# A change to a kernel

A Trainium2 kernel in raw Bass. Each change is traced through the code before it is run; then its result is given, and at the end why.

## The inputs

The reference program's inputs, by name, type and shape:

~~~text
x: float32 [64, 128, 128]
ctx_512: float32 [64, 77, 64]
L0_attn_W_in: float32 [512, 128]
L0_attn_b_in: float32 [512]
L0_attn_W_x: float32 [40, 256]
L0_attn_b_x: float32 [40]
L0_attn_W_dt: float32 [256, 8]
L0_attn_b_dt: float32 [256]
L0_attn_A_log: float32 [256, 16]
L0_attn_D: float32 [256]
L0_attn_W_out: float32 [128, 256]
L0_attn_b_out: float32 [128]
L0_xattn_ln1_g: float32 [128]
L0_xattn_ln1_b: float32 [128]
L0_xattn_ln2_g: float32 [128]
L0_xattn_ln2_b: float32 [128]
L0_xattn_a1_wq: float32 [16, 128, 32]
L0_xattn_a1_wk: float32 [16, 128, 32]
L0_xattn_a1_wv: float32 [16, 128, 32]
L0_xattn_a1_li1_w: float32 [512, 128]
L0_xattn_a1_li1_b: float32 [128]
L0_xattn_a1_lnx_g: float32 [128]
L0_xattn_a1_lnx_b: float32 [128]
L0_xattn_a1_lny_g: float32 [128]
L0_xattn_a1_lny_b: float32 [128]
L0_xattn_a1_ln3_g: float32 [128]
L0_xattn_a1_ln3_b: float32 [128]
L0_xattn_a1_li2_w: float32 [128, 512]
L0_xattn_a1_li2_b: float32 [512]
L0_xattn_a1_li3_w: float32 [512, 128]
L0_xattn_a1_li3_b: float32 [128]
L0_xattn_a2_wq: float32 [16, 128, 32]
L0_xattn_a2_wk: float32 [16, 64, 32]
L0_xattn_a2_wv: float32 [16, 64, 32]
L0_xattn_a2_li1_w: float32 [512, 128]
L0_xattn_a2_li1_b: float32 [128]
L0_xattn_a2_lnx_g: float32 [128]
L0_xattn_a2_lnx_b: float32 [128]
L0_xattn_a2_lny_g: float32 [64]
L0_xattn_a2_lny_b: float32 [64]
L0_xattn_a2_ln3_g: float32 [128]
L0_xattn_a2_ln3_b: float32 [128]
L0_xattn_a2_li2_w: float32 [128, 512]
L0_xattn_a2_li2_b: float32 [512]
L0_xattn_a2_li3_w: float32 [512, 128]
L0_xattn_a2_li3_b: float32 [128]
L0_ffn_W_r: float32 [128, 128]
L0_ffn_W_k: float32 [128, 128]
L0_ffn_W_v: float32 [128, 128]
L0_ffn_mu_r: float32 [128]
L0_ffn_mu_k: float32 [128]
L1_attn_q1_w: float32 [128, 128]
L1_attn_k1_w: float32 [128, 128]
L1_attn_k2_w: float32 [128, 128]
L1_attn_gw_w: float32 [1, 8]
L1_attn_sw_w: float32 [1, 8]
L1_attn_c_proj_w: float32 [128, 128]
L1_xattn_Wq: float32 [128, 128]
L1_xattn_bq: float32 [128]
L1_xattn_Wk: float32 [64, 128]
L1_xattn_bk: float32 [128]
L1_xattn_Wv: float32 [64, 128]
L1_xattn_bv: float32 [128]
L1_xattn_Wo: float32 [128, 128]
L1_xattn_bo: float32 [128]
L1_ffn_centroids: float32 [8, 128]
L1_ffn_gamma: float32 [8, 128]
L1_ffn_beta: float32 [8, 128]
L1_ffn_W1: float32 [8, 512, 128]
L1_ffn_b1: float32 [8, 512]
L1_ffn_W2: float32 [8, 128, 512]
L1_ffn_b2: float32 [8, 128]
~~~

## The kernel

This version passes the check below. Parts that the changes do not touch are left out, as marked.

~~~python
from contextlib import ExitStack
import numpy as np
import concourse.bass as bass
from concourse import mybir
F32 = mybir.dt.float32
BF16 = mybir.dt.bfloat16
I32 = mybir.dt.int32
U32 = mybir.dt.uint32
ALU = mybir.AluOpType
ACT = mybir.ActivationFunctionType
AX = mybir.AxisListType
T = 128
C = 128
P = 128
GROUP = 4
GT = GROUP * T
EPS = 1e-5
def needed(count):
    return not (isinstance(count, int) and count <= 0)
# ... lines 20 to 32 left out
class Phase:
# ... lines 34 to 38 left out
    def sb(self, name, shape, dt=F32):
        return self.stack.enter_context(self.nc.sbuf_tensor(f"{self.name}_{name}", shape, dt))
    def bank(self, name):
        return self.stack.enter_context(self.nc.psum_tensor(f"{self.name}_{name}", [P, 512], F32))
# ... lines 43 to 55 left out
        self.at, self.n, self.parts = {}, 0, []
# ... lines 57 to 59 left out
        self.at[name] = (self.n, a.shape)
# ... lines 61 to 64 left out
        for (at, shape), a in zip(self.at.values(), self.parts):
# ... lines 66 to 68 left out
        at, (rows, cols) = self.at[name]
# ... lines 70 to 82 left out
    for b in range(GROUP):
        op = dve.tensor_scalar(dst(b), src(b), mv[:, b, 0:1], rstd[:, b:b + 1], ALU.subtract, ALU.mult)
    return op
def ssm_phase(nc, env, name, wd, w):
    X, XB, XC, NG = env["X"], env["XB"], env["XC"], env["NG"]
    N = 16
    U = 8
    UNIT = 4 * GT
    QUADS = 4 * NG
    PJ, N_ACT, DT, YS = 10, 9, 5, 1
    PAIRS = U // 2
    VEC = 2 * GROUP
    SETUP = 5
    cdram = env["c_rows"]
    with Phase(nc, name) as ph:
        wt, loaded = env["weights"][name]
        V = lambda k: w.view(wt, k)
        ident, w_in, b_in, w_x, b_x, w_dt, a_log, d_skip, w_out, bor, block32 = (V(k) for k in (
            "ident", "w_in", "b_in", "w_x", "b_x", "w_dt", "a_log", "d_skip", "w_out", "bor", "block32"))
        RX = w_x.shape[1] // 2
        STEP = slice(32, 41)
        INPUT = slice(64, 80)
        xT = ph.sb("xT", [P, 2, GT])
        xi = ph.sb("xi", [P, 2, 2, GT])
        zs = ph.sb("zs", [P, 2, 2, GT])
        dbc = ph.sb("dbc", [80, GT])
        Bt = ph.sb("Bt", [P, GROUP * N])
        spl = ph.sb("spl", [P, 2, GT])
        delta = ph.sb("delta", [P, 2, 2, GT])
        dx = ph.sb("dx", [P, 2, GT])
        dxT = ph.sb("dxT", [P, 2, 2, GROUP, P])
        nega = ph.sb("nega", [P, 2 * N])
        skip = ph.sb("skip", [P, 2, P])
        dA = ph.sb("dA", [P, 2, UNIT])
        yg = ph.sb("yg", [P, 2, GT])
        xr = ph.sb("xr", [P, GROUP, C])
        r = ph.sb("r", [P, GROUP, C])
        stats = ph.sb("stats", [P, GROUP, 6])
        mv = ph.sb("mv", [P, GROUP, 2])
        rstd = ph.sb("rstd", [P, GROUP])
        shift = ph.sb("shift", [P, GROUP])
        power = ph.sb("power", [P, GROUP])
        next_stats = ph.sb("next_stats", [P, 2, GROUP, 6])
        next_mv = ph.sb("next_mv", [P, 2, GROUP, 2])
        next_rstd = ph.sb("next_rstd", [P, 2, GROUP])
        next_shift = ph.sb("next_shift", [P, 2, GROUP])
        db = ph.stack.enter_context(nc.psum_tensor(f"{name}_db", [P, UNIT], F32))
        hC2 = ph.sb("hC2", [P, 32, T])
        y_pair = ph.stack.enter_context(nc.psum_tensor(f"{name}_y", [P, 2, GT], F32))
        yp = [y_pair[:, i, :] for i in range(2)]
        pair = ph.stack.enter_context(nc.psum_tensor(f"{name}_pj", [P, 2, GT], F32))
        pj = [pair[:, i, :] for i in range(2)]
        (x_in, setup, power_set, proj_mm, proj_read, c_out, dt_ready, dx_ready, diag_ready,
         dA_ready, dB_mm, h_ready, hC_dve, hC_pool, y_mm, y_step, out_mm, xr_ready, r_ready, vec, pool_step,
         x_out) = (ph.sem(k) for k in (
             "x_in", "setup", "power_set", "proj_mm", "proj_read", "c_out", "dt_ready", "dx_ready",
             "diag_ready", "dA_ready", "dB_mm", "h_ready", "hC_dve", "hC_pool", "y_mm", "y_step",
             "out_mm", "xr_ready", "r_ready", "vec", "pool_step", "x_out"))
        xT_in = [ph.sem(f"xT_in{i}") for i in range(2)]
        c_in = [ph.sem(f"c_in{i}") for i in range(2)]
        mark, cleared = ph.sem("mark"), ph.sem("cleared")
        next_vec, next_step, next_normed = (ph.sem(k) for k in ("next_vec", "next_step", "next_normed"))
        block = ph.block()
        def c_there(eng, g, nq):
            eng.wait_ge(c_in[nq % 2], g * 32 + 16 * (nq // 2) + 16)
        def chunked(ap):
            return ap.rearrange("p (b c t) -> p b c t", b=GROUP, c=4)
        def by_chunk(ap):
            return ap.rearrange("p (c b t) -> p b c t", c=4, b=GROUP)
        def diag(slot, c):
            return XB[:, 16 * slot + 4 * c:16 * slot + 4 * c + 4, :]
        def c_wide(q, k):
            return XB[:, 32 + 16 * (q % 2) + 4 * k:32 + 16 * (q % 2) + 4 * k + 4, :]
        def states(p):
            return XC[:, 16 * (p % 2):16 * (p % 2) + 16, :]
        def weighted(p):
            tile, at = (XC, 32 + 16 * (p % 2)) if p % 4 < 2 else (hC2, 16 * (p % 2))
            return tile[:, at:at + 16, :]
        def quarters():
            for r in range(2):
# ... lines 163 to 171 stand in the diff
                return None
            return u, (p - lag) % U, g if p >= lag else g - 1
        def there(g):
            return not (isinstance(g, int) and not 0 <= g < NG)
        def run(eng, head, step, ahead=None):
            for p in range(U):
                head(0, 0, p)
            if ahead:
                ahead()
            step(0, 0)
            with eng.Fori(1, NG - 2, 2) as g:
                step(g, 1)
                step(g + 1, 0)
            step(NG - 1, 1)
            step(NG, 0)
        def more(g):
            return not (isinstance(g, int) and g >= NG - 1)
        @block.sync
        def _(sp):
            sp.dma_start(wt[:, :], wd).then_inc(loaded, 16)
            sp.dma_start(xT[:, 0, :], env["xT"][:, 0:GT]).then_inc(xT_in[0], 16)
            sp.dma_start(xT[:, 1, :], env["xT"][:, GT:2 * GT]).then_inc(xT_in[1], 16)
            for g in range(4):
                quarter = slice(g * NG, (g + 1) * NG)
                sp.dma_start(X[:, quarter, :], env["x"][:, quarter, :]).then_inc(x_in, 16)
            ahead, ahead_loaded, ahead_in_dram = env["next"][name]
            sp.dma_start(ahead[:, :], ahead_in_dram).then_inc(ahead_loaded, 16)
            def fetch(g, slot):
                sp.wait_ge(proj_mm, (g - 2) * PJ + 8)
                sp.dma_start(xT[:, slot, :], env["xT"][:, bass.ds(g * GT, GT)]).then_inc(xT_in[slot], 16)
            def c_put(g, slot):
                sp.wait_ge(proj_read, g * N_ACT + 3)
                sp.dma_start(cdram[slot], dbc[0:N, :]).then_inc(c_out, 16)
                sp.wait_ge(c_out, g * 16 + 16)
            def c_get(g, slot, nq):
                if needed(2 * (4 * g + nq) - 2):
                    sp.wait_ge(hC_pool, 2 * (4 * g + nq) - 2)
                    sp.wait_ge(hC_dve, 2 * (4 * g + nq) - 2)
                sp.dma_start(XB[:, 32 + 16 * (nq % 2):48 + 16 * (nq % 2), :],
                             bcast(cdram[slot].rearrange("n (b t) -> (n b) t", b=GROUP)[16 * nq:16 * nq + 16, :], 0, P))\
                    .then_inc(c_in[nq % 2], 16)
            def step(g, slot):
                for nq in (1, 2, 3):
                    c_get(g, slot, nq)
                if more(g):
                    c_put(g + 1, 1 - slot)
                    c_get(g + 1, 1 - slot, 0)
            c_put(0, 0)
            c_get(0, 0, 0)
            step(0, 0)
            with sp.Fori(1, NG - 2, 2) as g:
                fetch(g + 1, 0)
                step(g, 1)
                fetch(g + 2, 1)
                step(g + 1, 0)
            step(NG - 1, 1)
        @block.tensor
        def _(pe):
            pe.wait_ge(cleared, 1)
            for _ in range(2):
                pe.matmul(pj[1][:, :], dA[:, 0, 0:P], dA[:, 0, 0:GT])
            pe.wait_ge(loaded, 16)
            pe.wait_ge(setup, SETUP)
            def head(g, slot, p):
                at = g * N_ACT
                if p == 0:
                    pe.wait_ge(xT_in[slot], 8 * (g - slot) + 16)
                    for j in range(2):
                        if needed(at - 1 + j):
                            pe.wait_ge(proj_read, at - 1 + j)
                        pe.matmul(pj[j][:, :], w_in[:, j * P:(j + 1) * P], xT[:, slot, :]).then_inc(proj_mm, 1)
                if p == 1:
                    pe.wait_ge(proj_read, at + 2)
                    pe.matmul(pj[0][0:RX, :], w_x[:, 0:RX], xi[:, slot, 0, :], start=True, stop=False)
                    pe.matmul(pj[0][0:RX, :], w_x[:, RX:2 * RX], xi[:, slot, 1, :], start=False, stop=True)\
                        .then_inc(proj_mm, 1)
                if p == 2:
                    pe.wait_ge(proj_read, at + 4)
                    pe.sem_inc(mark, 1)
                    for c in range(4):
                        mm = pe.transpose(pj[1][:, c * N:(c + 1) * N], dbc[INPUT, c * P:(c + 1) * P], ident[INPUT, INPUT])
                    mm.then_inc(proj_mm, 1)
                    for j in range(2):
                        if j == 1:
                            pe.wait_ge(proj_read, at + 5)
                        pe.matmul(pj[j][:, :], w_dt[STEP, j * P:(j + 1) * P], dbc[STEP, :]).then_inc(proj_mm, 1)
                if p == 5:
                    pe.wait_ge(dt_ready, (g + 1) * DT)
                    for j in range(2):
                        if j == 1 and needed(g - 1):
                            pe.wait_ge(r_ready, g - 1)
                        pe.matmul(pj[1 - j][:, :], w_in[:, (2 + j) * P:(3 + j) * P], xT[:, slot, :]).then_inc(proj_mm, 1)
                if p == 6:
                    pe.wait_ge(dx_ready, g + 1)
                    pe.wait_ge(proj_read, at + 7)
                    for j in range(2):
                        for c in range(4):
                            mm = pe.transpose(pj[j][:, c * P:(c + 1) * P], dx[:, j, c * P:(c + 1) * P], ident)
                        mm.then_inc(proj_mm, 1)
            def step(g, slot):
                for p in range(U):
                    if there(g):
                        u, nq, half = g * U + p, p // 2, p % 2
# ... lines 275 to 288 stand in the diff
                        if p % 2 == 1:
                            if nq == 0 and needed(gy * YS):
                                pe.wait_ge(y_step, gy * YS)
                            pe.wait_ge(hC_pool, u + 1)
                        else:
                            pe.wait_ge(hC_dve, u + 1)
                        pe.sem_inc(mark, 1)
                        for k in ((0, 1) if p % 2 == 1 else (2, 3)):
                            for r, c, rows, cols in quarters():
                                mm = pe.matmul(yp[r][cols, :].rearrange("p (b t) -> p b t", b=GROUP), ident[rows, rows],
                                               of_state(weighted(at - 1 + c)[rows], k), start=(nq == 0 and k == 0),
                                               stop=(nq == 3 and k == 3))
                        if p % 2 == 0:
                            mm.then_inc(y_mm, 1)
                    if p == 3 and there(g):
                        for r, c, rows, cols in quarters():
                            pe.matmul(chunked(yp[r][cols, :]), skip[rows, c, rows], by_chunk(xi[rows, slot, c, :]),
                                      start=False, stop=False)
                    if p == 4 and there(g - 1):
                        pe.wait_ge(y_step, g * YS)
                        if more(g) and there(g):
                            pe.wait_ge(dt_ready, (g + 2) * DT)
                        for b in range(GROUP):
                            for half in range(2):
                                mm = pe.matmul(pj[0][:, b * C:(b + 1) * C], yg[:, half, b * T:(b + 1) * T],
                                               w_out[:, half * C:(half + 1) * C], start=(half == 0), stop=(half == 1))
                        mm.then_inc(out_mm, 1)
                    if there(g) and more(g):
                        head(g + 1, 1 - slot, p)
                        if p >= 6:
                            if p == 6:
                                pe.wait_ge(proj_read, (g + 2) * N_ACT)
                            for j in range(2):
                                pe.matmul(pj[j][:, :], ident, dxT[:, 1 - slot, j, :, :].rearrange("p c d -> p (c d)"))
            run(pe, head, step)
            keep_warm(pe, pj[1], ident, 6)
        @block.scalar
        def _(act):
            act.preload_act_table_set("natural_log_exp_and_others")
            act.wait_ge(loaded, 16)
            act.activation(nega[:, :], a_log, ACT.Exp).then_inc(setup, 1)
            act.wait_ge(cleared, 1)
            act.wait_ge(setup, SETUP)
            def head(g, slot, p):
                at = g * PJ
                if p == 0:
                    for j in range(2):
                        act.wait_ge(proj_mm, at + j + 1)
                        if needed((g - 2) * PAIRS + 2):
                            act.wait_ge(y_mm, (g - 2) * PAIRS + 2)
                        act.activation(by_chunk(xi[:, slot, j, :]), chunked(pj[j][:, :]), ACT.Identity, bias=b_in[:, j:j + 1])\
                            .then_inc(proj_read, 1)
                if p == 1:
                    act.wait_ge(proj_mm, at + 3)
                    if needed(g):
                        act.wait_ge(c_out, g * 16)
                    act.activation(chunked(dbc[0:41, :]), by_chunk(pj[0][0:41, :]), ACT.Identity, bias=b_x[0:41, :])\
                        .then_inc(proj_read, 1)
                    act.activation(dbc[INPUT, :], pj[0][INPUT, :], ACT.Identity, bias=b_x[INPUT, :]).then_inc(proj_read, 1)
                if p == 2:
                    act.wait_ge(proj_mm, at + 4)
                    if needed(g * GROUP):
                        act.wait_ge(diag_ready, g * GROUP)
                    act.activation(Bt[:, :], pj[1][:, 0:GROUP * N], ACT.Identity).then_inc(proj_read, 1)
                    for j in range(2):
                        act.wait_ge(proj_mm, at + 5 + j)
                        if needed(g * DT):
                            act.wait_ge(dt_ready, g * DT)
                        act.activation(spl[:, j, :], pj[j][:, :], ACT.Abs).then_inc(dt_ready, 1)
                if p == 3:
                    act.wait_ge(dt_ready, g * DT + 2)
                    act.activation(spl[:, :, :], spl[:, :, :], ACT.Exp, scale=-1.0).then_inc(dt_ready, 1)
                    act.wait_ge(dt_ready, g * DT + 3)
                    act.activation(spl[:, :, :], spl[:, :, :], ACT.Ln, bias=1.0).then_inc(dt_ready, 1)
                if p == 5:
                    for j in range(2):
                        act.wait_ge(proj_mm, at + 7 + j)
                        if needed((g - 1) * YS):
                            act.wait_ge(y_step, (g - 1) * YS)
                        act.activation(zs[:, slot, j, :], pj[1 - j][:, :], ACT.Silu, bias=b_in[:, 2 + j:3 + j]).then_inc(proj_read, 1)
                    act.preload_act_table_set("natural_log_exp_and_others")
                if p == 6:
# ... lines 371 to 377 stand in the diff
                u, nq, half = g * U + p, p // 2, p % 2
# ... lines 379 to 388 stand in the diff
                for p in range(U):
                    if there(g):
                        if p < U - 1:
                            decay(g, slot, p + 1)
                        elif more(g):
                            decay(g + 1, 1 - slot, 0)
                    elif p == 0:
                        next_norm()
                    if p == 7 and there(g - 1):
                        act.wait_ge(pool_step, g * 4)
                        for b in range(GROUP):
                            o = act.activation(X[:, (g - 1) * GROUP + b, :], r[:, b, :], ACT.Identity, scale=rstd[:, b:b + 1],
                                               bias=shift[:, b:b + 1])
                        o.then_inc(x_out, 1)
                    if there(g) and more(g):
                        head(g + 1, 1 - slot, p)
            def next_norm():
                act.wait_ge(hC_dve, NG * U)
                act.wait_ge(hC_pool, NG * U)
                for n in range(2):
                    act.wait_ge(next_step, 4 * n + 4)
                    for b in range(GROUP):
                        o = act.activation(XC[:, n * GROUP + b, :], X[:, n * GROUP + b, :], ACT.Identity,
                                           scale=next_rstd[:, n, b:b + 1], bias=next_shift[:, n, b:b + 1])
                    o.then_inc(next_normed, 1)
            run(act, head, step, lambda: decay(0, 0, 0))
        @block.vector
        def _(dve):
            dve.memset(dA[:, :, :], 0.0).then_inc(cleared, 1)
            dve.wait_ge(loaded, 16)
            for j in range(2):
                dve.tensor_scalar(skip[:, j, :], ident, d_skip[:, j:j + 1], None, ALU.mult).then_inc(setup, 1)
            dve.memset(Bt[:, :], 0.0).then_inc(setup, 1)
            dve.wait_ge(cleared, 1)
            dve.wait_ge(setup, 4)
            dve.tensor_scalar(nega[:, :], nega[:, :], -1.0, None, ALU.mult).then_inc(setup, 1)
            dve.wait_ge(setup, SETUP)
            def head(g, slot, p):
                if p == 3:
                    dve.wait_ge(dt_ready, g * DT + 4)
                    if needed((g - 1) * U - 1):
                        dve.wait_ge(dA_ready, (g - 1) * U)
                    dve.scalar_tensor_tensor(delta[:, slot].rearrange("p a t -> p (a t)"),
                                             pair[:, :, :].rearrange("p a t -> p (a t)"), 0.0,
                                             spl[:, :, :].rearrange("p a t -> p (a t)"), ALU.max, ALU.add)\
                        .then_inc(dt_ready, 1)
            def step(g, slot):
# ... lines 436 to 448 stand in the diff
                        dve.tensor_tensor(of_state(weighted(p), 3), of_state(states(p), 3), c_wide(nq, 3), ALU.mult)\
                            .then_inc(hC_dve, 1)
                    if p == 0 and not there(g):
                        next_rows()
                    if p == 2 and there(g - 1):
                        dve.wait_ge(y_mm, g * PAIRS)
                        if needed(g - 1):
                            dve.wait_ge(out_mm, g - 1)
                        dve.tensor_tensor(yg[:, :, :].rearrange("p r t -> p (r t)"),
                                          y_pair[:, :, :].rearrange("p r t -> p (r t)"),
                                          zs[:, 1 - slot].rearrange("p r t -> p (r t)"), ALU.mult).then_inc(y_step, 1)
                    if p == 4 and there(g - 1):
                        dve.wait_ge(out_mm, g)
                        dve.wait_ge(xr_ready, g)
                        if needed(g - 1):
                            dve.wait_ge(x_out, g - 1)
                        dve.tensor_tensor(r[:, :, :], by_batch(pj[0][:, :]), xr[:, :, :], ALU.add).then_inc(r_ready, 1)
                    if p == 5 and there(g - 1):
                        dve.wait_ge(r_ready, g)
                        row_stats(dve, lambda b: r[:, b, :], stats[:, :, :], mv[:, :, :], vec, (g - 1) * VEC, mark)
                    if there(g) and more(g):
                        head(g + 1, 1 - slot, p)
            def next_rows():
                dve.wait_ge(x_out, 2)
                for n in range(2):
                    row_stats(dve, lambda b: X[:, n * GROUP + b, :], next_stats[:, n], next_mv[:, n], next_vec, n * VEC, mark)
            run(dve, head, step)
        @block.gpsimd
        def _(pool):
            pool.memset(power[:, :], -0.5).then_inc(power_set, 1)
            pool.wait_ge(power_set, 1)
            pool.wait_ge(loaded, 16)
            pool.wait_ge(setup, SETUP)
            def head(g, slot, p):
                if p in (2, 3, 5, 6):
# ... lines 484 to 490 stand in the diff
                            .then_inc(diag_ready, 1)
                if p == 4:
                    pool.wait_ge(dt_ready, (g + 1) * DT)
                    if needed(g * PJ):
                        pool.wait_ge(proj_mm, g * PJ)
                    for j in range(2):
                        o = pool.tensor_tensor(by_chunk(dx[:, j, :]), chunked(delta[:, slot, j, :]),
                                               by_chunk(xi[:, slot, j, :]), ALU.mult)
                    o.then_inc(dx_ready, 1)
            def step(g, slot):
# ... lines 501 to 515 stand in the diff
                                           ALU.add).then_inc(xr_ready, 1)
                    if p == 1 and not there(g):
                        pool.wait_ge(env["weights"]["self"][1], 16)
                        for n in range(2):
                            next_inverse(n)
                        for n in range(2):
                            next_spread(n)
                    if there(g) and more(g):
                        head(g + 1, 1 - slot, p)
                    if p == 5 and there(g - 1):
                        pool.wait_ge(vec, g * VEC)
                        if needed(g - 1):
                            pool.wait_ge(x_out, g - 1)
                        pool.sem_inc(mark, 1)
                        inv_std(pool, power[:, :], mv[:, :, :], rstd[:, :], pool_step, (g - 1) * 4)
                        pool.wait_ge(pool_step, (g - 1) * 4 + 2)
                        pool.tensor_tensor(shift[:, :], mv[:, :, 0], rstd[:, :], ALU.mult).then_inc(pool_step, 1)
                        pool.wait_ge(pool_step, (g - 1) * 4 + 3)
                        pool.sem_inc(mark, 1)
                        pool.tensor_scalar(shift[:, :], shift[:, :], -1.0, None, ALU.mult).then_inc(pool_step, 1)
            def next_inverse(n):
                pool.wait_ge(next_vec, (n + 1) * VEC)
                pool.sem_inc(mark, 1)
                inv_std(pool, power[:, :], next_mv[:, n], next_rstd[:, n], next_step, 4 * n)
                pool.wait_ge(next_step, 4 * n + 2)
                pool.tensor_tensor(next_shift[:, n], next_mv[:, n, :, 0], next_rstd[:, n], ALU.mult).then_inc(next_step, 1)
                pool.wait_ge(next_step, 4 * n + 3)
                pool.sem_inc(mark, 1)
                pool.tensor_scalar(next_shift[:, n], next_shift[:, n], -1.0, None, ALU.mult).then_inc(next_step, 1)
            def next_spread(n):
                gain, offset = env["self_vectors"]
                rows = XC[:, n * GROUP:(n + 1) * GROUP, :]
                pool.wait_ge(next_normed, n + 1)
                pool.sem_inc(mark, 1)
                pool.tensor_tensor(rows, rows, bcast(gain, 1, GROUP), ALU.mult).then_inc(next_step, 1)
                pool.wait_ge(next_step, 2 * n + 9)
                pool.sem_inc(mark, 1)
                pool.tensor_tensor(rows, rows, bcast(offset, 1, GROUP), ALU.add).then_inc(next_step, 1)
            run(pool, head, step)
def wide_attention_phase(nc, env, name, wd, w, kind):
    X, XB, XC, NG = env["X"], env["XB"], env["XC"], env["NG"]
    own = kind == "self"
    D = 32
    HD = 16 * D
    TK = T if own else env["S"]
    CK = C if own else env["CTX"]
    NT = HD // P
    N = NG * GROUP
    SCALE = float(D) ** -0.5
    with Phase(nc, name) as ph:
        wt, loaded = env["weights"][name]
        V = lambda k: w.view(wt, k)
        ident, wq, wk, wv, wo, bor, gx, bx, gy, by, sel = (V(k) for k in (
            "ident", "wq", "wk", "wv", "wo", "bor", "gx", "bx", "gy", "by", "sel"))
        bias_q, bias_k, bias_v = ph.sb("bias_q", [P, NT]), ph.sb("bias_k", [P, NT]), ph.sb("bias_v", [P, HD])
        pick = ph.sb("pick", [P, 4, P], BF16)
        ident16 = ph.sb("ident16", [P, P], BF16)
        ones = ph.sb("ones", [P, 32])
        xin = ph.sb("xin", [P, GROUP, C])
        xT = ph.sb("xT", [P, GT])
        qT = ph.sb("qT", [P, 2, NT, GT])
        kT = ph.sb("kT", [P, 2, NT, GROUP * TK])
        v = ph.sb("v", [P, 2, GROUP, HD])
        stats = ph.sb("stats", [P, 2, GROUP, 6])
        mv = ph.sb("mv", [P, 2, GROUP, 2])
        rstd = ph.sb("rstd", [P, 2, GROUP])
        power = ph.sb("power", [P, GROUP])
        shift = ph.sb("shift", [P, 2, GROUP])
        if own:
            pm = ph.sb("pm", [P, 2, 4, GT])
        else:
            ctx_t = ph.sb("ctx_t", [P, 2, GROUP, CK])
            cT = ph.sb("cT", [P, 2 * TK])
        nmax = ph.sb("nmax", [P, 4, 4])
        nsplit = ph.sb("nsplit", [P, 4, 32], BF16)
        nmT = ph.sb("nmT", [P, 2, T], BF16)
        pT = ph.sb("pT", [P, 2, 4, GT])
        rinv = ph.sb("rinv", [P, GT])
        oT = ph.sb("oT", [P, NT, T])
        scores = [ph.stack.enter_context(nc.psum_tensor(f"{name}_scores{i}", [P, 2, 512], F32)) for i in range(2)]
# ... lines 596 to 651 left out
        def half(h):
            return slice(CK * h, CK * h + CK)
        def k_cols(j):
            return slice(2 * TK * (j % 3), 2 * TK * (j % 3) + 2 * TK)
# ... lines 656 to 672 left out
        def _(pe):
# ... lines 674 to 726 left out
            def first_scores(n):
# ... lines 728 to 736 left out
                for j in range(NT):
                    for r in range(4):
                        rows = slice(32 * r, 32 * r + 32)
# ... lines 740 to 749 left out
            def second_scores(n):
                s, b = n // GROUP % 2, n % GROUP
                pe.wait_ge(nmT_ready, n + 1)
                for j in range(NT):
                    for r in range(4):
# ... lines 755 to 758 left out
                        rows = slice(32 * r, 32 * r + 32)
                        pe.matmul(sc[r][0:TK, j * T:(j + 1) * T], pick[rows, j, 0:TK], nmT[rows, n % 2, :],
                                  start=True, stop=False)
                    for r in range(4):
                        rows = slice(32 * r, 32 * r + 32)
# ... lines 764 to 774 left out
            def weighted(n):
                s, b = n // GROUP % 2, n % GROUP
                if b == 0:
                    pe.wait_ge(by_dve, (n // GROUP + 1) * N_DVE)
                if own:
                    pe.wait_ge(mask_ready, 4 * n + 4)
                if n:
                    pe.wait_ge(out_read, n)
                for j in range(NT):
                    for r in range(4):
                        hd = j * P + 32 * r
                        mm = pe.matmul(ob[32 * r:32 * r + 32, j * T:(j + 1) * T], v[0:TK, s, b, hd:hd + 32],
                                       (pm if own else pT)[0:TK, n % 2, r, j * T:(j + 1) * T])
                mm.then_inc(pv_mm, 1)
# ... lines 789 to 800 left out
            for t in BEATS:
# ... lines 802 to 815 left out
                if there(t - 3):
                    weighted(t - 3)
# ... lines 818 to 903 left out
        def _(dve):
# ... lines 905 to 988 left out
            def add(n):
                dve.wait_ge(out_mm, n + 1)
                dve.wait_ge(x1b_ready, n // GROUP + 1)
                dve.tensor_tensor(XB[:, n, :], ob[:, 0:C], XB[:, n, :], ALU.add).then_inc(out_read, 1)
# ... lines 993 to 1036 left out
        def _(pool):
# ... lines 1038 to 1053 left out
            def x1_spread(g):
                gb = slice(g * GROUP, (g + 1) * GROUP)
# ... lines 1056 to 1078 left out
            def residual(g):
                gb = slice(g * GROUP, (g + 1) * GROUP)
# ... lines 1081 to 1083 left out
                pool.tensor_tensor(XB[:, gb, :], XC[:, gb, :], bcast(bor, 1, GROUP), ALU.add).then_inc(x1b_ready, 1)
# ... lines 1085 to 1103 left out
            def advance(n):
                pool.wait_ge(out_read, n + 1)
                pool.tensor_tensor(XC[:, n, :], XC[:, n, :], XB[:, n, :], ALU.add).then_inc(xc_ready, 1)
# ... lines 1107 to 1121 left out
def narrow_attention_phase(nc, env, name, wd, w):
    X, NG = env["X"], env["NG"]
# ... lines 1124 to 1130 left out
    with Phase(nc, name) as ph:
# ... lines 1132 to 1181 left out
        row = env["XB"][:, :, :].rearrange("p n t -> p (n t)")[:, 0:RING * GROUP * W].rearrange("p (n w) -> p n w", w=W)
        spare = env["XB"][:, :, :].rearrange("p n t -> p (n t)")[:, RING * GROUP * W:RING * GROUP * W + 8 * GROUP * TK]
# ... lines 1184 to 1213 left out
        def half(h):
            return slice(CK * h, CK * h + CK)
# ... lines 1216 to 1220 left out
        def ring(g):
            return slice(g % RING * GROUP, (g % RING + 1) * GROUP)
# ... lines 1223 to 1226 left out
        def _(sp):
            ahead, ahead_loaded, ahead_in_dram = env["next"][name]
            sp.dma_start(ahead[:, :], ahead_in_dram).then_inc(ahead_loaded, 16)
            for g in range(NG):
# ... lines 1231 to 1233 left out
                if 1 <= g <= E + 1:
                    at = slice((g - 1) * FE, g * FE)
# ... lines 1236 to 1246 left out
        def _(pe):
# ... lines 1248 to 1275 left out
            def first_scores(n):
# ... lines 1277 to 1280 left out
                for two in range(2):
                    if n >= 3:
                        pe.wait_ge(exp_ready, 4 * (n - 3) + 2 * two + 2)
                    elif n:
                        pe.wait_ge(max_ready, 4 * (n - 1) + 2 * two + 2)
                    for r in (2 * two, 2 * two + 1):
                        rows = slice(32 * r, 32 * r + 32)
# ... lines 1288 to 1297 left out
            def second_scores(n):
                s, b = n // GROUP % 2, n % GROUP
                pe.wait_ge(nmT_ready, n + 1)
                for j in range(4):
                    for r in range(4):
# ... lines 1303 to 1306 left out
                        rows = slice(32 * r, 32 * r + 32)
                        pe.matmul(sc[r][0:TK, j * T:(j + 1) * T], pick[rows, j, 0:TK], nmT[rows, b % 2, :],
                                  start=(j == 0), stop=False)
                for r in range(4):
                    rows = slice(32 * r, 32 * r + 32)
# ... lines 1312 to 1324 left out
            def weighted(n):
                s, b = n // GROUP % 2, n % GROUP
                if b == 0:
                    pe.wait_ge(v_ready, 2 * (n // GROUP) + 2)
                if n:
                    pe.wait_ge(out_read, n)
                for j in range(4):
                    for r in range(4):
                        mm = pe.matmul(ob[32 * r:32 * r + 32, 0:T], v[0:TK, s, b, r, 32 * j:32 * j + 32],
                                       pT[0:TK, n % 2, r, j * T:(j + 1) * T], start=(j == 0), stop=(j == 3))
                mm.then_inc(pv_mm, 1)
# ... lines 1336 to 1369 left out
            for t in BEATS:
# ... lines 1371 to 1388 left out
                if there(t - 3):
                    weighted(t - 3)
# ... lines 1391 to 1658 left out
def mlp_phase(nc, env, name, wd, w, last):
    X, XB, XC, NG = env["X"], env["XB"], env["XC"], env["NG"]
    YS = 3
    with Phase(nc, name) as ph:
# ... lines 1663 to 1681 left out
        (bias_mm, folded, power_set, vec_x, vec_y, pool_x, pool_y, z_ready, z_turned, zT_ready, h_mm, h_ready,
         y_mm, resid_ready, y_ready, y_normed, y_scaled, out_ready) = (ph.sem(k) for k in (
             "bias_mm", "folded", "power_set", "vec_x", "vec_y", "pool_x", "pool_y", "z_ready", "z_turned",
             "zT_ready", "h_mm", "h_ready", "y_mm", "resid_ready", "y_ready", "y_normed", "y_scaled", "out_ready"))
# ... lines 1686 to 1692 left out
        def rows_of(g):
            return slice(g * GROUP, (g + 1) * GROUP)
# ... lines 1695 to 1699 left out
        def _(pe):
# ... lines 1701 to 1712 left out
            def hidden(g, j):
                pe.wait_ge(zT_ready, g + 1)
                if g:
                    pe.wait_ge(h_ready, 4 * (g - 1) + j + 1)
                pe.matmul(hp[j][:, :], w2[:, j * P:(j + 1) * P], zT[:, g % 2, :]).then_inc(h_mm, 1)
            def second(g, b):
                if b == 0:
                    pe.wait_ge(h_ready, 4 * (g + 1))
# ... lines 1721 to 1737 left out
        def _(act):
# ... lines 1739 to 1744 left out
            def hidden(g, j):
# ... lines 1746 to 1748 left out
                act.activation(h[:, g % 2, j, :], hp[j][:, :], ACT.Gelu, bias=bias2[:, j:j + 1]).then_inc(h_ready, 1)
# ... lines 1750 to 1756 left out
        def _(dve):
            def stats_x(g):
                if g >= 2:
                    dve.wait_ge(pool_x, 2 * (g - 1))
                row_stats(dve, lambda b: XB[:, g * GROUP + b, :], statx[:, g % 2], mvx[:, g % 2], vec_x, g * VEC, mark)
            def norm_x(g):
# ... lines 1763 to 1765 left out
                normalise(dve, lambda b: z[:, g % 2, b, :], lambda b: XB[:, g * GROUP + b, :], mvx[:, g % 2],
# ... lines 1767 to 1836 left out
def channel_mix_phase(nc, env, name, wd, w):
    X, NG = env["X"], env["NG"]
# ... lines 1839 to 1988 left out
def linear_attention_phase(nc, env, name, wd, w):
    X, XC, NG = env["X"], env["XC"], env["NG"]
# ... lines 1991 to 1997 left out
    with Phase(nc, name) as ph:
# ... lines 1999 to 2064 left out
        def _(pe):
# ... lines 2066 to 2105 left out
            def scores(keys, queries, b, done):
                for r in range(4):
                    rows = slice(32 * r, 32 * r + 32)
# ... lines 2109 to 2116 left out
            def step(g, slot, more):
                for p in range(GROUP):
                    if now := lagged(g, p, 0, slot):
# ... lines 2120 to 2122 left out
                        if needed(2 * (n - 1)):
# ... lines 2124 to 2159 left out
                    if now := lagged(g, p, 1, slot):
# ... lines 2161 to 2165 left out
                        if needed(n - 1):
# ... lines 2167 to 2177 left out
        def _(act):
# ... lines 2179 to 2220 left out
            def step(g, slot, more):
                for p in range(GROUP):
                    if now := lagged(g, p, 0, slot):
                        n, _, b, s = now
                        act.wait_ge(s1_mm, n + 1)
                        if needed(n - 1):
# ... lines 2227 to 2231 left out
                    if now := lagged(g, p, 1, slot):
                        n, _, b, s = now
                        act.wait_ge(s2_mm, n + 1)
                        if needed(n - 1):
# ... lines 2236 to 2238 left out
                    if now := lagged(g, p, 1, slot):
                        n, _, b, s = now
                        act.wait_ge(av1_mm, n + 1)
                        if needed(n - 1):
# ... lines 2243 to 2256 left out
        def _(dve):
# ... lines 2258 to 2305 left out
            def step(g, slot, more):
                for p in range(GROUP):
                    if now := lagged(g, p, 3, slot):
                        n, _, b, s = now
                        dve.wait_ge(av2_mm, n + 1)
                        if needed(n):
                            dve.wait_ge(out_mm, n)
                        dve.tensor_tensor(o12T[:, :], acc[b % 2][:, 3 * T:4 * T], o1T[:, b % 2, :], ALU.add).then_inc(o12_ready, 1)
                    if now := lagged(g, p, 0, slot):
                        n, _, b, s = now
                        dve.wait_ge(s1_mm, n + 1)
                        if needed(n - 1):
# ... lines 2318 to 2321 left out
                    if now := lagged(g, p, 2, slot):
# ... lines 2323 to 2326 left out
                        if needed(n - 1):
# ... lines 2328 to 2337 left out
                    if now := lagged(g, p, 1, slot):
                        n, _, b, s = now
                        dve.wait_ge(s2_mm, n + 1)
                        if needed(n - 1):
# ... lines 2342 to 2354 left out
        def _(pool):
# ... lines 2356 to 2361 left out
            def head(g, slot, half):
                if half == (2, 0):
                    if needed((g - 1) * GROUP):
# ... lines 2365 to 2395 left out
def experts_phase(nc, env, name, wd, w, out):
    X, XB, XC, NG, E = env["X"], env["XB"], env["XC"], env["NG"], env["E"]
    table = env["sorted"]
    NB = NG * GROUP
# ... lines 2400 to 2415 left out
    with Phase(nc, name) as ph:
# ... lines 2417 to 2444 left out
        zT = lambda s: XB[:, 8 + 4 * s:12 + 4 * s, :].rearrange("p a t -> p (a t)")
        z = lambda s: XB[:, 16 + 4 * s:20 + 4 * s, :]
        r = lambda s: XB[:, 24 + 4 * s:28 + 4 * s, :]
        res = lambda s: XB[:, 32 + 4 * s:36 + 4 * s, :]
        hid = lambda s: XB[:, 40 + 4 * s:44 + 4 * s, :]
# ... lines 2450 to 2641 left out
def decoder_kernel(nc, dram, weights, NB, S, CTX, E, out, phases=PHASES):
    ctx = ExitStack()
    with ctx:
        X, XB, XC = (ctx.enter_context(nc.sbuf_tensor(n, [P, NB, C], F32)) for n in ("X", "XB", "XC"))
        env = {"X": X, "XB": XB, "XC": XC, "NG": NB // GROUP, "S": S, "CTX": CTX, "E": E}
# ... lines 2647 to 2657 left out
        at, (_, n) = weights["experts"].at["w2"]
# ... lines 2659 to 2686 left out
def rows(v, times=1):
# ... lines 2688 to 2691 left out
def lay_out_weights(i):
    f = {k: np.asarray(v) for k, v in i.items()}
    ident = np.eye(P, dtype=np.float32)
    at = np.arange(P)
# ... lines 2696 to 2793 left out
    E, F, _ = a("W1").shape
    NB = f["x"].shape[0]
# ... lines 2796 to 2838 left out
~~~

## The check

Each version is built for the chip and then run in the instruction-level simulator with its race detector on. The run must end, and the outputs must be finite and agree with the reference within bounds. A version can fail by a data race, a semaphore race, a deadlock, NaN or inf, wrong values, a read of memory that it has not written, or a refusal by the build. The simulator fills memory that was never written with NaN and refuses most reads of bytes that still belong to an earlier tile.

## Change 1, to the kernel above

~~~diff
--- before.py
+++ after.py
@@ -163,9 +163,11 @@
                 for c in range(2):
                     yield r, c, slice(64 * r, 64 * r + 64), slice(64 * c, 64 * c + 64)
         def of_batch(tile, b):
-            return tile[:, b * GT:(b + 1) * GT].rearrange("p (k t) -> p k t", k=4)
+            return tile.rearrange("p (h b k t) -> p h b k t", h=2, b=GROUP, k=2)[:, :, b, :, :]
+        def in_half(ap, part):
+            return ap[:, part * 2 * GT:(part + 1) * 2 * GT]
         def of_state(ap, k):
-            return ap.rearrange("p (b k) t -> p b k t", k=4)[:, :, k, :]
+            return ap.rearrange("p (h b k) t -> p h b k t", h=2, k=2)[:, k // 2, :, k % 2, :]
         def lagged(g, p, lag):
             u = g * U + (p - lag)
             if isinstance(u, int) and not 0 <= u < NG * U:
@@ -275,14 +277,16 @@
                         if p == 0:
                             pe.wait_ge(proj_read, (g + 1) * N_ACT)
                             pe.wait_ge(diag_ready, (g + 1) * GROUP)
-                        if needed(u):
-                            pe.wait_ge(h_ready, u)
-                        for c in range(4):
-                            for b in range(GROUP):
-                                rows = slice(32 * b, 32 * b + 32)
-                                mm = pe.matmul(of_batch(db, b)[:, :, 32 * c:32 * c + 32], dxT[rows, slot, half, c, :],
-                                               diag(slot, c)[rows, nq, :].rearrange("p (k t) -> p k t", k=4))
-                        mm.then_inc(dB_mm, 1)
+                        for part in range(2):
+                            if needed(u):
+                                pe.wait_ge(h_ready, 2 * u - 1 + part)
+                            two = slice(2 * part, 2 * part + 2)
+                            for c in range(4):
+                                for b in range(GROUP):
+                                    rows = slice(32 * b, 32 * b + 32)
+                                    mm = pe.matmul(of_batch(db, b)[:, part, :, 32 * c:32 * c + 32], dxT[rows, slot, half, c, :],
+                                                   diag(slot, c)[rows, nq, :].rearrange("p (k t) -> p k t", k=4)[:, two, :])
+                            mm.then_inc(dB_mm, 1)
                     if now := lagged(g, p, 3 - p % 2):
                         u, at, gy = now
                         nq = at // 2
@@ -371,7 +375,7 @@
                     for j in range(2):
                         act.wait_ge(proj_mm, at + 9 + j)
                         if needed((g - 1) * U):
-                            act.wait_ge(dB_mm, (g - 1) * U)
+                            act.wait_ge(dB_mm, 2 * ((g - 1) * U))
                         act.activation(dxT[:, slot, j, :, :].rearrange("p c d -> p (c d)"), pj[j][:, :], ACT.Identity)\
                             .then_inc(proj_read, 1)
             def decay(g, slot, p):
@@ -379,10 +383,10 @@
                 if p == 0:
                     act.wait_ge(dt_ready, (g + 1) * DT)
                 if needed(u - 1):
-                    act.wait_ge(h_ready, u - 1)
+                    act.wait_ge(h_ready, 2 * u - 2)
                 for k in range(4):
                     n = half * N + 4 * nq + k
-                    o = act.activation(dA[:, p % 2, :].rearrange("p (b k t) -> p b k t", b=GROUP, k=4)[:, :, k, 1:T],
+                    o = act.activation(dA[:, p % 2, :].rearrange("p (h b k t) -> p h b k t", h=2, b=GROUP, k=2)[:, k // 2, :, k % 2, 1:T],
                                        by_batch(delta[:, slot, half, :])[:, :, 1:T], ACT.Exp, scale=nega[:, n:n + 1])
                 o.then_inc(dA_ready, 1)
             def step(g, slot):
@@ -436,13 +440,15 @@
                 for p in range(U):
                     if there(g):
                         u, nq, half = g * U + p, p // 2, p % 2
-                        dve.wait_ge(dB_mm, u + 1)
                         dve.wait_ge(dA_ready, u + 1)
                         if needed(u - 1):
                             dve.wait_ge(hC_pool, u - 1)
-                        dve.tensor_tensor_scan(states(p).rearrange("p m t -> p (m t)"), dA[:, p % 2, :], db[:, :], 0.0,
-                                               ALU.mult, ALU.add).then_inc(h_ready, 1)
-                        dve.wait_ge(h_ready, u + 1)
+                        for part in range(2):
+                            dve.wait_ge(dB_mm, 2 * u + 1 + part)
+                            dve.tensor_tensor_scan(in_half(states(p).rearrange("p m t -> p (m t)"), part),
+                                                   in_half(dA[:, p % 2, :], part), in_half(db[:, :], part), 0.0,
+                                                   ALU.mult, ALU.add).then_inc(h_ready, 1)
+                        dve.wait_ge(h_ready, 2 * u + 2)
                         c_there(dve, g, nq)
                         if needed(g * PAIRS + nq - 1):
                             dve.wait_ge(y_mm, g * PAIRS + nq - 1)
@@ -484,7 +490,7 @@
                     if p == 2:
                         pool.wait_ge(proj_read, g * N_ACT + 5)
                         if needed((g - 1) * U):
-                            pool.wait_ge(dB_mm, (g - 1) * U)
+                            pool.wait_ge(dB_mm, 2 * ((g - 1) * U))
                     for c in {2: (0,), 3: (1,), 5: (2,), 6: (3,)}[p]:
                         pool.tensor_tensor(diag(slot, c).rearrange("p q (k t) -> p (q k) t", k=4),
                                            bcast(Bt[:, c * N:(c + 1) * N], 2, 32), bcast(block32, 1, N), ALU.mult)\
@@ -501,15 +507,17 @@
                 for p in range(U):
                     if there(g):
                         u, nq = g * U + p, p // 2
-                        pool.wait_ge(h_ready, u + 1)
+                        pool.wait_ge(h_ready, 2 * u + 1)
                         c_there(pool, g, nq)
                         if needed(g * PAIRS + nq - 1):
                             pool.wait_ge(y_mm, g * PAIRS + nq - 1)
                         pool.tensor_tensor(
-                            weighted(p).rearrange("p (b k) t -> p b k t", k=4)[:, :, 0:3, :],
-                            states(p).rearrange("p (b k) t -> p b k t", k=4)[:, :, 0:3, :],
-                            XB[:, 32 + 16 * (nq % 2):48 + 16 * (nq % 2), :].rearrange("p (k b) t -> p b k t", k=4)[:, :, 0:3, :],
-                            ALU.mult).then_inc(hC_pool, 1)
+                            weighted(p)[:, 0:8, :].rearrange("p (b k) t -> p b k t", k=2),
+                            states(p)[:, 0:8, :].rearrange("p (b k) t -> p b k t", k=2),
+                            XB[:, 32 + 16 * (nq % 2):40 + 16 * (nq % 2), :].rearrange("p (k b) t -> p b k t", k=2), ALU.mult)
+                        pool.wait_ge(h_ready, 2 * u + 2)
+                        pool.tensor_tensor(of_state(weighted(p), 2), of_state(states(p), 2), c_wide(nq, 2), ALU.mult)\
+                            .then_inc(hC_pool, 1)
                     if p == 1 and there(g - 1):
                         pool.wait_ge(x_in, 64)
                         pool.tensor_tensor(xr[:, :, :], X[:, bass.ds((g - 1) * GROUP, GROUP), :], bcast(bor, 1, GROUP),
~~~

### Trace

1. Hunks in order.
   - `of_batch`, `in_half`, `of_state`: order inside the 2048-column unit changes from (b k t) to (h b k t). This touches PSUM `db` and SBUF `dA`, `XC`, `hC2`.
   - PE: the `dB_mm` matmuls are split into `part` 0 and 1, each waiting `h_ready` at `2 * u - 1 + part` and incrementing `dB_mm`.
   - ACT head: wait on `dB_mm` doubled.
   - ACT `decay`: wait on `h_ready` becomes `2 * u - 2`, with a new `dA` view.
   - DVE: one scan becomes two, with two `dB_mm` waits and a final wait of `2 * u + 2`.
   - Pool head: `dB_mm` wait doubled.
   - Pool step: one 3-state product becomes one over states 0, 1 and one over state 2.

2. Column layout. `of_batch(db, b)` selects h*1024 + b*256 + k*128 + t. `in_half` takes columns 0..1023 or 1024..2047. Part 0 holds k = 0, 1 of all batches and part 1 holds k = 2, 3. `of_state(ap, 3)` takes rows 8 + 2b + 1, and state 2 takes 8 + 2b. In `decay`, state k lands at half `k // 2`, inner `k % 2`. All agree. Column t = 0 of each run is a multiple of 128, is never written by `decay` (`1:T`), and keeps the zero of `dve.memset(dA...)`. Each scan therefore resets at every run, and starting part 1 from 0.0 is harmless.

3. Do the C operands match? `c_wide(nq, 3)` is rows 44..47 (nq even), ordered by b. Pool's slice 32..39 as `(k b)` with k=2 gives rows 32 + 4k + b, shape [128, 4, 2, 128]. `states(p)[:, 0:8]` as `(b k)` gives the same shape. State 2 uses rows 40..43. The values agree. All of this is SBUF, legal for Pool.

4. `h_ready` counts. Scan u gives 2u+1 after part 0 and 2u+2 after part 1.
   - u=0: PE does not wait, and `db` is unused.
   - u=1: part 0 waits 1 (scan 0 part 0), part 1 waits 2.
   - u=9: waits 17 and 18, again scan 8's parts.
   - Last u = 8*NG-1: waits 16*NG-3 and 16*NG-2, both reached.
   `decay` for u rewrites slot u%2, last read by scan u-2, whose second increment brings the count to 2u-2: exact. For u=1 `needed(0)` is false, and slot 1 has had no reader yet.

5. `dB_mm` counts. Unit u gives 2u+1 and 2u+2; DVE waits `2 * u + 1 + part`. The heads formerly waited for (g-1)*8 units and now wait 2*(g-1)*8, the same units. This covers the overwrite of `dxT` and `diag`. No cycle appears: PE unit u's `h_ready` waits need only scan u-1, and scan u-1 itself waits only for PE unit u-1, plus the same decay and product waits as before.

6. Does moving the waits expose `states` or `weighted`? Scan u waits `hC_pool` at u-1, which covers Pool's unit u-2, the last reader of slot u%2. DVE's own unit u-2 read precedes the scan on its queue, and `h_ready` waits sit between them. Pool's first product waits 2u+1 and reads only rows 0..7 of the unit, written by scan part 0. Its second waits 2u+2. Only the second product increments `hC_pool`. Could PE see the first unfinished? The Trainium skill's GPSIMD page says each core starts instruction N+1 after finishing its share of N, and completion needs all eight cores, so the second's completion includes the first. The two products write disjoint rows and neither reads the other's output. DVE writes state 3 only, so Pool and DVE are also disjoint.

7. DVE against PE in PSUM. One bank is 512 columns. Part 0 occupies columns 0..1023, banks 0 and 1; part 1 occupies banks 2 and 3. While scan part 0 reads banks 0 and 1, PE may write banks 2 and 3. While scan part 1 reads banks 2 and 3, PE may write unit u+1 part 0 into banks 0 and 1 after `h_ready` 2u+1. Different banks throughout, so these two engines stay apart.

8. PE against itself. Take c = 0, part = 0, with `rows = slice(32 * b, 32 * b + 32)`:
   - b=0: operands at partitions 0..31, row tile 0, output columns 0..31 and 128..159, bank 0.
   - b=1: partitions 32..63, row tile 32, output columns 256..287 and 384..415, bank 0.
   - b=2: partitions 64..95, row tile 64, output columns 512..543 and 640..671, bank 1.
   - b=3: partitions 96..127, row tile 96, output columns 768..799 and 896..927, bank 1.
   Every output spans all 128 partitions, since `dxT[rows, slot, half, c, :]` has 128 columns. So b=0 and b=1 write one bank in all four quadrants from different row tiles. In the former layout, `tile[:, b * GT:(b + 1) * GT]` put batch b in bank b alone, so row tiles never met.

9. Does anything order b=0 before b=1? The inner loop issues the four matmuls with no wait between them; `mm.then_inc(dB_mm, 1)` follows the last only. The Trainium skill's TensorE page says matmuls in different row groups run concurrently, starting about 4 ns apart. Its page "PSUM — Partial Sum Buffer" says different row tiles may not access one PSUM bank at the same time, and that such writes into one bank × quadrant raise the collision or give wrong sums. Start and completion in program order do not separate overlapping streams. Each output is 64 columns, at least the 4 fp32 columns for which the error was measured. Disjoint columns give no protection.

10. Does another rule excuse it? The y matmuls use row tiles `64 * r` with outputs in `yp[r]`, one bank per row tile, and `skip` follows the same pattern. There, column tiles share a bank on disjoint partitions, which is allowed. In `db` the partitions coincide. Part 1 repeats the conflict in banks 2 and 3. The `has_written` bits do not matter here, because no accumulating call is printed for `db`.

11. Operand forms. `tile.rearrange` is now called on `db` itself rather than on a slice. Whether a handle offers that cannot be settled from the printed lines, so it leaves a small chance of a build refusal. Matmul output [128, 2, 32] matches the moving operand [32, 2, 32], and each output stays inside one bank.

12. Weighing. Counts, indices and cross-engine order close. The fault that stands is that the first unit's first pair of matmuls, row tiles 0 and 32, write bank 0 over the same partitions with nothing between them, on every schedule. That is a PSUM bank conflict and is met before any output. The forecast is failure by that conflict; a refusal at the handle is the lesser possibility.

Verdict before the run: it fails with a data race (chance of passing: 14 in 100).

### Result

The version failed with a data race.

~~~text
PsumBankConflict: PSUM bank conflict (core 0): PE WRITE(ssm_db) and the earlier PE WRITE(ssm_db) both use PSUM bank 0, partitions 0-31, and nothing orders them: the earlier instruction is PE instruction #23 and engine PE is only synchronized with PE instructions through #22. PSUM collision: two Tensor Engine matmuls from different row tiles (stationary operands at SBUF partitions 0 and 32, tiling mode 32x128) write the same PSUM bank quadrant (partitions 0-127 and 0-127) without ordering. The PE array runs different row tiles of one tiling mode concurrently; on trn2 this is NRT error 1004 (PSUM_COLLISION) at 4 or more fp32 columns per matmul and silently wrong sums at 1-2 columns.
Prior Instruction I-252 :  PE Matmult wait:S[ssm_diag_ready]>=4 out=[dt.float32@ssm_db_set:[[2048, 128], [128, 2], [1, 32]]] in=[dt.float32@XB_set:[[8192, 32], [1, 64]], dt.float32@ssm_dxT_set:[[2048, 32], [1, 128]]] start_tensor_calc=True stop_tensor_calc=True tile_size=(32, 128) tile_position=(0, 0) 
Current Instruction I-253 :  PE Matmult out=[dt.float32@ssm_db_set+256:[[2048, 128], [128, 2], [1, 32]]] in=[dt.float32@XB_set+262144:[[8192, 32], [1, 64]], dt.float32@ssm_dxT_set+65536:[[2048, 32], [1, 128]]] start_tensor_calc=True stop_tensor_calc=True tile_size=(32, 128) tile_position=(32, 0) 
~~~

## Trying a fix

Steps 8 and 9 found this fault. Prior I-252 is row tile 0 at `ssm_db`; current I-253 is row tile 32 at `ssm_db+256`, both in bank 0 with nothing between them. The `of_batch` layout causes it. Keeping one row tile per bank cures it, so splitting the halves by batch pairs serves.

~~~diff
--- before.py
+++ after.py
@@ -164,9 +164,9 @@
                     yield r, c, slice(64 * r, 64 * r + 64), slice(64 * c, 64 * c + 64)
         def of_batch(tile, b):
-            return tile.rearrange("p (h b k t) -> p h b k t", h=2, b=GROUP, k=2)[:, :, b, :, :]
+            return tile[:, b * GT:(b + 1) * GT].rearrange("p (k t) -> p k t", k=4)
         def in_half(ap, part):
             return ap[:, part * 2 * GT:(part + 1) * 2 * GT]
         def of_state(ap, k):
-            return ap.rearrange("p (h b k) t -> p h b k t", h=2, k=2)[:, k // 2, :, k % 2, :]
+            return ap.rearrange("p (b k) t -> p b k t", k=4)[:, :, k, :]
         def lagged(g, p, lag):
             u = g * U + (p - lag)
@@ -281,10 +281,9 @@
                             if needed(u):
                                 pe.wait_ge(h_ready, 2 * u - 1 + part)
-                            two = slice(2 * part, 2 * part + 2)
                             for c in range(4):
-                                for b in range(GROUP):
+                                for b in (2 * part, 2 * part + 1):
                                     rows = slice(32 * b, 32 * b + 32)
-                                    mm = pe.matmul(of_batch(db, b)[:, part, :, 32 * c:32 * c + 32], dxT[rows, slot, half, c, :],
-                                                   diag(slot, c)[rows, nq, :].rearrange("p (k t) -> p k t", k=4)[:, two, :])
+                                    mm = pe.matmul(of_batch(db, b)[:, :, 32 * c:32 * c + 32], dxT[rows, slot, half, c, :],
+                                                   diag(slot, c)[rows, nq, :].rearrange("p (k t) -> p k t", k=4))
                             mm.then_inc(dB_mm, 1)
                     if now := lagged(g, p, 3 - p % 2):
@@ -387,5 +386,5 @@
                 for k in range(4):
                     n = half * N + 4 * nq + k
-                    o = act.activation(dA[:, p % 2, :].rearrange("p (h b k t) -> p h b k t", h=2, b=GROUP, k=2)[:, k // 2, :, k % 2, 1:T],
+                    o = act.activation(dA[:, p % 2, :].rearrange("p (b k t) -> p b k t", b=GROUP, k=4)[:, :, k, 1:T],
                                        by_batch(delta[:, slot, half, :])[:, :, 1:T], ACT.Exp, scale=nega[:, n:n + 1])
                 o.then_inc(dA_ready, 1)
@@ -512,11 +511,14 @@
                         if needed(g * PAIRS + nq - 1):
                             pool.wait_ge(y_mm, g * PAIRS + nq - 1)
-                        pool.tensor_tensor(
-                            weighted(p)[:, 0:8, :].rearrange("p (b k) t -> p b k t", k=2),
-                            states(p)[:, 0:8, :].rearrange("p (b k) t -> p b k t", k=2),
-                            XB[:, 32 + 16 * (nq % 2):40 + 16 * (nq % 2), :].rearrange("p (k b) t -> p b k t", k=2), ALU.mult)
-                        pool.wait_ge(h_ready, 2 * u + 2)
-                        pool.tensor_tensor(of_state(weighted(p), 2), of_state(states(p), 2), c_wide(nq, 2), ALU.mult)\
-                            .then_inc(hC_pool, 1)
+                        for part in range(2):
+                            if part:
+                                pool.wait_ge(h_ready, 2 * u + 2)
+                            rows = slice(8 * part, 8 * part + 8)
+                            o = pool.tensor_tensor(
+                                weighted(p)[:, rows, :].rearrange("p (b k) t -> p b k t", k=4)[:, :, 0:3, :],
+                                states(p)[:, rows, :].rearrange("p (b k) t -> p b k t", k=4)[:, :, 0:3, :],
+                                XB[:, 32 + 16 * (nq % 2):48 + 16 * (nq % 2), :].rearrange("p (k b) t -> p b k t", k=4)[:, 2 * part:2 * part + 2, 0:3, :],
+                                ALU.mult)
+                        o.then_inc(hC_pool, 1)
                     if p == 1 and there(g - 1):
                         pool.wait_ge(x_in, 64)
~~~

Batch b again fills bank b from row tile 32b, so no two row tiles share a bank. Part 0 owns banks 0 and 1 with state rows 0 to 7, part 1 the rest; both scans, their counts and the early Pool product stay. The risks are a wrong index in the new Pool views and a race hidden behind the first stop. All counts agree on recount, so passing is much the likelier outcome. Chance of passing: 88 in 100.

The patched version passed the check.

The run confirms that the batch split, the two scans and their counts pass together; the patched version was not run on a chip. The patch cures the fault and adds no wait. It gives up the split by state: Pool's early product now takes states 0 to 2 of batches 0 and 1, and the halved layout is gone. No hunk was tested alone.

## Why change 1 failed

The deciding rule is on the Trainium skill's PSUM page: different row tiles may not access one PSUM bank at the same time, and software has to order them. Before the change, `tile[:, b * GT:(b + 1) * GT]` gave each batch, and so each row tile, its own bank. A chip would be harmed: each output has 64 columns, and the skill page measured error 1004 at four or more.

The trace in hindsight. The forecast was right, and steps 8 and 9 decided it. The build accepted `rearrange` on `db` itself, which settles the doubt in step 11. The failing run stopped at the second matmul into `db`, before any scan or Pool product of steps 2 to 6 could run. The patched version keeps the wait `2 * u - 1 + part`, one `dB_mm` increment per part and a single `hC_pool` increment after the second Pool product, and it passed, which supports the counts of steps 4 to 6. Its products are split by batch, so the layout of step 2 and the split by state in steps 3 and 6 remain untested.

To carry over. When a change reorders columns of a PSUM tensor written by matmuls from different row tiles, recompute the bank of each row tile's output; disjoint columns in one bank and quadrant do not keep concurrent row tiles apart.
